# A change to a kernel

A Trainium2 kernel in Tile for eight cores. Each change is traced through the code before it is run; then its result is given, and at the end why.

## The inputs

From the reference program:

~~~python
kernel_name = 'mk_seq_postln_d1_jaxref_r4_9d5e8f'
~~~

The reference program's inputs, by name, type and shape, before any split over the cores:

~~~text
L0_attn_hidden_states: bfloat16 [1, 2048, 512]
L0_attn_Wq: bfloat16 [512, 2048]
L0_attn_bq: bfloat16 [2048]
L0_attn_Wcmp: bfloat16 [512, 1]
L0_attn_bcmp: bfloat16 [1]
L0_attn_Wk: bfloat16 [512, 128]
L0_attn_bk: bfloat16 [128]
L0_attn_Wv: bfloat16 [512, 128]
L0_attn_bv: bfloat16 [128]
L0_attn_Wlk: bfloat16 [512, 2048]
L0_attn_blk: bfloat16 [2048]
L0_attn_Wlv: bfloat16 [512, 2048]
L0_attn_blv: bfloat16 [2048]
L0_attn_qn_w: bfloat16 [128]
L0_attn_kn_w: bfloat16 [128]
L0_attn_Wo: bfloat16 [2048, 512]
L0_attn_bo: bfloat16 [512]
L0_ffn_gate_w: bfloat16 [16, 512]
L0_ffn_expert_bias: bfloat16 [16]
L0_ffn_w1: bfloat16 [16, 512, 352]
L0_ffn_w2: bfloat16 [16, 352, 512]
L0_ffn_w3: bfloat16 [16, 512, 352]
L0_ffn_sw1: bfloat16 [512, 704]
L0_ffn_sw2: bfloat16 [704, 512]
L0_ffn_sw3: bfloat16 [512, 704]
~~~

## The kernel

This version passes the check below.

~~~python
from concourse import mybir
import concourse.bass as bass
import numpy as np
import ml_dtypes
A = mybir.AluOpType
ACT = mybir.ActivationFunctionType
X = mybir.AxisListType.X
BF = mybir.dt.bfloat16
F = mybir.dt.float32
ALL = ("core_a", "core_b", "hbm")
RG = [list(range(8))]
NEG = -1e30
NT = 16
NA = 14
def input_shard_spec():
    col = (None, ALL)
    return {
        "L0_attn_Wq": col,
        "L0_attn_Wlk": col,
        "L0_attn_Wlv": col,
        "L0_attn_bq": (ALL,),
        "L0_attn_blk": (ALL,),
        "L0_attn_blv": (ALL,),
    }
def _tables():
    half = 32
    inv = 1.0 / 10000.0 ** (np.arange(half, dtype=np.float32) * np.float32(2.0 / 64))
    inv = inv.astype(np.float32)
    def cs(pos):
        ang = pos.astype(np.float32)[..., None] * inv
        c, s = np.cos(ang), np.sin(ang)
        cc = np.concatenate([c, c], -1)
        ss = np.concatenate([-s, s], -1)
        return cc, ss
    p = np.arange(128)[:, None]
    cc, ss = cs(np.arange(NT)[None, :] * 128 + p)
    ce, se = cs((np.arange(4)[None, :] * 128 + p + 1) * 4 - 1)
    return cc, ss, ce, se
def kernel(tc, ins, outs):
    nc = tc.nc
    out = outs[0][:]
    bf = ml_dtypes.bfloat16
    g = {k[3:]: v[:] for k, v in ins.items()}
    x = g["attn_hidden_states"][0]
    def inline(a, name):
        return nc.inline_tensor(np.ascontiguousarray(a), name=name)
    ccn, ssn, cen, sen = _tables()
    q_ = np.arange(128)[:, None]
    k_ = np.arange(128)[None, :]
    mprev = np.where(k_ >= q_, 0.0, NEG)
    mcur = np.where(k_ <= q_, 0.0, NEG)
    cmask = np.where(np.arange(32)[None, :] * 4 + 3 <= q_, 0.0, NEG)
    bmask = (q_ // 4 == np.arange(32)[None, :]).astype(np.float32)
    e0 = np.zeros((128, 128)); e0[0] = 1.0
    ident = np.eye(128)
    cb = np.concatenate([ident, 0.5 * ident, e0, mprev, mcur, cmask, bmask], 1).astype(bf)
    cb_d = inline(cb, "cb")
    tabd = inline(np.stack([ccn, ssn], 2).astype(np.float32), "tab")
    tabed = inline(np.stack([cen, sen], 2).astype(np.float32), "tabe")
    idf_d = inline(np.eye(128, dtype=np.float32), "idf")
    pid = nc.sync.partition_id()
    tt, ts = nc.vector.tensor_tensor, nc.vector.tensor_scalar
    def collective(o, i, **kw):
        with tc.collective(replica_groups=RG, shared_outs=[o], sems=1) as cc:
            (r,) = cc.sems
            n = cc.remote_dma_broadcast_einops(o, i, remote_sem=r, **kw)
            cc.wait_inc(r, n, acquire=[o])
    with (
        tc.sbuf_pool(name="keep", bufs=1) as K,
        tc.sbuf_pool(name="kwk", bufs=2) as KW,
        tc.tile_pool(name="dr", bufs=1, space=bass.MemoryType.DRAM) as DR,
        tc.psum_pool(name="ps", bufs=1) as PS,
    ):
        def pR(shape, dt=F):
            return PS.tile(shape, dt, tag="R", bufs=3, name="pR")
        def pS(shape, dt=F):
            return PS.tile(shape, dt, tag="S", bufs=2, name="pS")
        def pQ(shape, dt=F):
            return PS.tile(shape, dt, tag="Q", bufs=2, name="pQ")
        def pL(shape, dt=F):
            return PS.tile(shape, dt, tag="L", bufs=1, name="pL")
        cbt = K.tile([128, cb.shape[1]], BF, name="cbt")
        ide, idh, e0t = cbt[:, 0:128], cbt[:, 128:256], cbt[:, 256:384]
        mloc, cmk, bmk = cbt[:, 384:640], cbt[:, 640:672], cbt[:, 672:704]
        idf = K.tile([128, 128], F, name="idf")
        mhalf = K.tile([128, 8], F, name="mhalf")
        wo = K.tile([128, 16, 512], BF, name="wo")
        w1a = K.tile([128, 4, 2816], BF, name="w1a")
        w3a = K.tile([128, 4, 2816], BF, name="w3a")
        w2a = K.tile([128, NA, 512], BF, name="w2a")
        s1 = K.tile([128, 4, 704], BF, name="s1")
        s3 = K.tile([128, 4, 704], BF, name="s3")
        s2 = K.tile([128, 6, 512], BF, name="s2")
        rctx = [K.tile([128, 8, 256], BF, name=f"rctx{r}") for r in range(2)]
        xres = K.tile([128, 2, 512], BF, name="xres")
        bot = K.tile([128, 512], BF, name="bot")
        gw = K.tile([16, 512], BF, name="gw")
        gwT = K.tile([128, 4, 16], F, name="gwT")
        eb = K.tile([128, 16], BF, name="eb")
        x1, x1T, cwb = [], [], []
        def post_tiles(P, r):
            x1.append(P.tile([128, 512], F, name=f"x1_{r}"))
            x1T.append(P.tile([128, 4, 128], BF, name=f"x1T{r}"))
            cwb.append(P.tile([128, 16, 128], BF, name=f"cwb{r}"))
        post_tiles(K, 0)
        cwd = [DR.tile([16, 128], BF, name=f"cwd{r}") for r in range(2)]
        w2v = g["ffn_w2"].rearrange("e h d -> (e h) d").rearrange("(k p) d -> p k d", p=128)
        def layernorm(o, s):
            st6 = KW.tile([128, 6], F, tag="st6", name="st6")
            mv = KW.tile([128, 2], F, tag="mv", name="mv")
            rs = KW.tile([128, 1], F, tag="rs", name="rs")
            nc.vector.bn_stats(out=st6[:], in_=s)
            nc.vector.bn_aggr(out=mv[:], in_=st6[:])
            ts(out=rs[:], in0=mv[:, 1:2], scalar1=1e-5, scalar2=None, op0=A.add)
            nc.gpsimd.tensor_tensor(out=rs[:], in0=rs[:], in1=mhalf[:, 0:1], op=A.pow)
            ts(out=o, in0=s, scalar1=mv[:, 0:1], scalar2=rs[:], op0=A.subtract, op1=A.mult)
        def post(r):
            p = pR([128, 512]) if r else pQ([128, 512])
            for R_ in range(8):
                for h in range(2):
                    nc.tensor.matmul(p[:], lhsT=rctx[r][:, R_, 128 * h:128 * h + 128], rhs=wo[:, 2 * R_ + h], start=(R_ == 0 and h == 0), stop=False)
                if R_ % 2:
                    yield
            nc.tensor.matmul(p[:], lhsT=e0t, rhs=bot[:], start=False, stop=True)
            sres = KW.tile([128, 512], F, tag="sres", bufs=1, name="sres")
            tt(out=sres[:], in0=p[:], in1=xres[:, r], op=A.add)
            layernorm(x1[r][:], sres[:])
            yield
            pt = pR([128, 4, 128])
            for k in range(4):
                nc.tensor.transpose(pt[:, k], x1[r][:, 128 * k:128 * k + 128], idf[:])
            x1Tf = KW.tile([128, 4, 128], F, tag="x1Tf", bufs=1, name="x1Tf")
            nc.scalar.copy(out=x1T[r][:], in_=pt[:])
            nc.vector.tensor_copy(out=x1Tf[:], in_=pt[:])
            yield
            pg = pR([128, 16])
            for k in range(4):
                nc.tensor.matmul(pg[:], lhsT=x1Tf[:, k], rhs=gwT[:, k], start=(k == 0), stop=(k == 3))
            sc = KW.tile([128, 16], F, tag="sc", name="sc")
            ts(out=sc[:], in0=pg[:], scalar1=-80.0, scalar2=-1.0, op0=A.max, op1=A.mult)
            nc.scalar.activation(out=sc[:], in_=sc[:], func=ACT.Exp)
            ts(out=sc[:], in0=sc[:], scalar1=1.0, scalar2=None, op0=A.add)
            nc.vector.reciprocal(out=sc[:], in_=sc[:])
            sb = KW.tile([128, 16], F, tag="sb", name="sb")
            tt(out=sb[:], in0=sc[:], in1=eb[:], op=A.add)
            gp = KW.tile([128, 8], F, tag="gp", name="gp")
            nc.vector.memset(gp[:], NEG)
            nc.vector.reduce_max(out=gp[:, 0:4], in_=sb[:].rearrange("p (a b) -> p a b", b=4), axis=X)
            t8 = KW.tile([128, 8], F, tag="t8", name="t8")
            nc.vector.max(out=t8[:], in_=gp[:])
            gm = KW.tile([128, 4], F, tag="gm", name="gm")
            ts(out=gm[:], in0=gp[:, 0:4], scalar1=t8[:, 1:2], scalar2=None, op0=A.is_ge)
            ts(out=gm[:], in0=gm[:], scalar1=1e30, scalar2=NEG, op0=A.mult, op1=A.add)
            sb4 = sb[:].rearrange("p (a b) -> p a b", b=4)
            tt(out=sb4, in0=sb4, in1=gm[:].unsqueeze(2).to_broadcast([128, 4, 4]), op=A.add)
            t82 = KW.tile([128, 8], F, tag="t82", name="t82")
            nc.vector.max(out=t82[:], in_=sb[:])
            den = KW.tile([128, 1], F, tag="den", name="den")
            cw = KW.tile([128, 16], F, tag="cw", name="cw")
            nc.vector.scalar_tensor_tensor(out=cw[:], in0=sb[:], scalar=t82[:, 3:4], in1=sc[:], op0=A.is_ge, op1=A.mult, accum_out=den[:])
            nc.vector.reciprocal(out=den[:], in_=den[:])
            ts(out=cw[:], in0=cw[:], scalar1=den[:], scalar2=None, op0=A.mult)
            yield
            pcw = pR([16, 128])
            nc.tensor.transpose(pcw[:], cw[:], idf[:])
            cwT = KW.tile([16, 128], BF, tag="cwT", name="cwT")
            nc.vector.tensor_copy(out=cwT[:], in_=pcw[:])
            nc.sync.dma_start(out=cwd[r][:], in_=cwT[:])
            nc.sync.dma_start(out=cwb[r][:], in_=cwd[r][:].partition_broadcast(128))
        with (
            tc.sbuf_pool(name="att", bufs=1) as T,
            tc.sbuf_pool(name="wk", bufs=2) as W,
        ):
            wqkv = T.tile([128, 4, 768], BF, name="wqkv")
            wkv = T.tile([128, 4, 256], BF, name="wkv")
            wc = T.tile([128, 4, 1], BF, name="wc")
            brow = T.tile([128, 768 + 256], BF, name="brow")
            wn = T.tile([128, 2, 128], BF, name="wn")
            wn2 = T.tile([128, 2, 2, 64], F, name="wn2")
            ckT = T.tile([128, 512], BF, name="ckT")
            cv = T.tile([128, 4, 128], BF, name="cv")
            ctxT = [T.tile([128, 8, 256], BF, name=f"ctxT{r}") for r in range(2)]
            psp_bufs = [T.tile([128, 2, 512], BF, name=f"psp{i}") for i in range(2)]
            xv = x.rearrange("(t p) d -> p t d", p=128)
            xn, tabs, ft = [None] * 4, [None] * 4, [None] * NT
            def load_chunk(c):
                s4 = slice(4 * c, 4 * c + 4)
                xn[c] = W.tile([128, 4, 512], BF, tag="xn", bufs=2, name="xn")
                nc.sync.dma_start(out=xn[c][:], in_=xv[:, s4])
            def load_tab(c):
                tabs[c] = W.tile([128, 4, 2, 64], F, tag="tab", bufs=2, name="tab")
                nc.sync.dma_start(out=tabs[c][:], in_=tabd[:][:, 4 * c:4 * c + 4])
            nc.vector.memset(mhalf[:], -0.5)
            nc.gpsimd.memset(brow[:], 0.0)
            nc.scalar.dma_start(out=cbt[:], in_=cb_d[:])
            load_chunk(0)
            nc.scalar.dma_start(out=wc[:], in_=g["attn_Wcmp"].rearrange("(k p) o -> p k o", p=128))
            nc.scalar.dma_start(out=idf[:], in_=idf_d[:])
            for i, (n, w) in enumerate((("bq", "Wq"), ("blk", "Wlk"), ("blv", "Wlv"))):
                nc.sync.dma_start(out=wqkv[:, :, 256 * i:256 * i + 256], in_=g["attn_" + w].rearrange("(k p) d -> p k d", p=128))
            nc.scalar.dma_start(out=wn[:, 0], in_=g["attn_qn_w"].partition_broadcast(128))
            nc.scalar.dma_start(out=wn[:, 1], in_=g["attn_kn_w"].partition_broadcast(128))
            for i, n in enumerate(("bq", "blk", "blv")):
                nc.scalar.dma_start(out=brow[0:1, 256 * i:256 * i + 256], in_=g["attn_" + n].unsqueeze(0))
            load_tab(0)
            for i, n in enumerate(("k", "v")):
                nc.sync.dma_start(out=wkv[:, :, 128 * i:128 * i + 128], in_=g["attn_W" + n].rearrange("(k p) d -> p k d", p=128))
            for i, n in enumerate(("k", "v")):
                nc.sync.dma_start(out=brow[0:1, 768 + 128 * i:768 + 128 * i + 128], in_=g["attn_b" + n].unsqueeze(0))
            tabe = T.tile([128, 4, 2, 64], F, name="tabe")
            nc.sync.dma_start(out=tabe[:], in_=tabed[:])
            load_chunk(1)
            load_tab(1)
            nc.gpsimd.memset(bot[:], 0.0)
            for i in range(2):
                nc.gpsimd.tensor_copy(out=wn2[:, i, 0], in_=wn[:, i, 0:64])
                nc.gpsimd.tensor_copy(out=wn2[:, i, 1, 0:32], in_=wn[:, i, 32:64])
                nc.gpsimd.tensor_copy(out=wn2[:, i, 1, 32:64], in_=wn[:, i, 0:32])
            def fold(t):
                c, tl = t // 4, t % 4
                ft[t] = W.tile([128, 2, 2, 64], F, tag="ft", bufs=3, name="ft")
                nc.gpsimd.tensor_tensor(out=ft[t][:], in0=tabs[c][:, tl].unsqueeze(1).to_broadcast([128, 2, 2, 64]), in1=wn2[:], op=A.mult)
            xT = [None] * 4
            def load_late(i):
                if i == 0:
                    nc.sync.dma_start(out=bot[0:1, :], in_=g["attn_bo"].unsqueeze(0))
                    nc.sync.dma_start(out=eb[:], in_=g["ffn_expert_bias"].partition_broadcast(128))
                    nc.sync.dma_start(out=gw[:], in_=g["ffn_gate_w"])
                    nc.sync.dma_start(out=wo[:], in_=g["attn_Wo"].rearrange("(k p) d -> p k d", p=128))
                    nc.sync.dma_start(out=xres[:, 0], in_=x[bass.ds(pid * 128, 128), :])
                    nc.sync.dma_start(out=xres[:, 1], in_=x[bass.ds(pid * 128 + 1024, 128), :])
                elif i == 1:
                    nc.sync.dma_start(out=s1[:], in_=g["ffn_sw1"].rearrange("(k p) h -> p k h", p=128))
                    nc.sync.dma_start(out=s3[:], in_=g["ffn_sw3"].rearrange("(k p) h -> p k h", p=128))
                    nc.sync.dma_start(out=s2[:, 0:5], in_=g["ffn_sw2"][0:640].rearrange("(k p) d -> p k d", p=128))
                    nc.sync.dma_start(out=s2[0:64, 5], in_=g["ffn_sw2"][640:704])
                    for e in range(8):
                        for d, s in ((w1a, "ffn_w1"), (w3a, "ffn_w3")):
                            nc.sync.dma_start(out=d[:, :, 352 * e:352 * e + 352], in_=g[s][e].rearrange("(k p) h -> p k h", p=128))
                    nc.sync.dma_start(out=w2a[:], in_=w2v[:, 0:NA])
            def chunk(c):
                xT[c] = W.tile([128, 4, 512], BF, tag="xT", bufs=2, name="xT")
                for t2 in range(2):
                    p = pR([128, 4, 256], BF)
                    for i in range(2):
                        for k in range(4):
                            nc.tensor.transpose(p[:, k, 128 * i:128 * i + 128], xn[c][:, 2 * t2 + i, 128 * k:128 * k + 128], ide)
                    if t2 == 0 or c == 0:
                        nc.vector.tensor_copy(out=xT[c][:, :, 256 * t2:256 * t2 + 256], in_=p[:])
                    else:
                        nc.scalar.copy(out=xT[c][:, :, 256:512], in_=p[:])
                    if t2 == 0:
                        yield
            def compress(c):
                pl = pR([128, 4])
                for t in range(4):
                    for k in range(4):
                        nc.tensor.matmul(pl[:, t:t + 1], lhsT=xT[c][:, k, 128 * t:128 * t + 128], rhs=wc[:, k, :], start=(k == 0), stop=(k == 3))
                L = W.tile([128, 4], F, tag="L", name="L")
                nc.vector.tensor_copy(out=L[:], in_=pl[:])
                yield
                plt = pR([4, 128])
                nc.tensor.transpose(plt[:], L[:], idf[:])
                LT = W.tile([4, 32, 4], F, tag="LT", name="LT")
                mg = W.tile([4, 32], F, tag="mg", name="mg")
                v = plt[:].rearrange("p (a b) -> p a b", b=4)
                nc.vector.reduce_max(out=mg[:], in_=v, axis=X)
                tt(out=LT[:], in0=v, in1=mg[:].unsqueeze(2).to_broadcast([4, 32, 4]), op=A.subtract)
                nc.scalar.activation(out=LT[:], in_=LT[:], func=ACT.Exp)
                yield
                nc.vector.reduce_sum(out=mg[:], in_=LT[:], axis=X)
                nc.vector.reciprocal(out=mg[:], in_=mg[:])
                tt(out=LT[:], in0=LT[:], in1=mg[:].unsqueeze(2).to_broadcast([4, 32, 4]), op=A.mult)
                yield
                pw = pR([128, 4])
                nc.tensor.transpose(pw[:], LT[:].rearrange("p a b -> p (a b)"), idf[0:4, 0:4])
                wt = W.tile([128, 4], F, tag="wt", name="wt")
                nc.vector.tensor_copy(out=wt[:], in_=pw[:])
                Ws = W.tile([128, 4, 32], BF, tag="Ws", name="Ws")
                tt(out=Ws[:], in0=bmk.unsqueeze(1).to_broadcast([128, 4, 32]), in1=wt[:].unsqueeze(2).to_broadcast([128, 4, 32]), op=A.mult)
                yield
                pe = pR([128, 4, 128])
                for k in range(4):
                    for t in range(4):
                        nc.tensor.matmul(pe[:, k, 32 * t:32 * t + 32], lhsT=xn[c][:, t, 128 * k:128 * k + 128], rhs=Ws[:, t, :], start=True, stop=True)
                ET = W.tile([128, 4, 128], BF, tag="ET", name="ET")
                nc.scalar.copy(out=ET[:], in_=pe[:])
                yield
                p = pR([128, 256])
                for k in range(4):
                    nc.tensor.matmul(p[:], lhsT=ET[:, k], rhs=wkv[:, k, :], start=(k == 0), stop=False)
                nc.tensor.matmul(p[:], lhsT=e0t, rhs=brow[:, 768:1024], start=False, stop=True)
                sE = W.tile([128, 1], F, tag="sE", name="sE")
                j = W.tile([128, 128], BF, tag="junk", name="junk")
                nc.scalar.activation(out=j[:], in_=p[:, 0:128], func=ACT.Square, accum_out=sE[:])
                AE = W.tile([128, 64], F, tag="AE", name="AE")
                BE = W.tile([128, 64], F, tag="BE", name="BE")
                AEb = W.tile([128, 128], BF, tag="AEb", name="AEb")
                if c == 0:
                    tt(out=tabe[:], in0=tabe[:], in1=wn2[:, 1].unsqueeze(1).to_broadcast([128, 4, 2, 64]), op=A.mult)
                tt(out=AE[:], in0=p[:, 0:64], in1=tabe[:, c, 0], op=A.mult)
                tt(out=BE[:, 0:32], in0=p[:, 32:64], in1=tabe[:, c, 1, 0:32], op=A.mult)
                tt(out=BE[:, 32:64], in0=p[:, 0:32], in1=tabe[:, c, 1, 32:64], op=A.mult)
                tt(out=AEb[:, 0:64], in0=AE[:], in1=BE[:], op=A.add)
                tt(out=AEb[:, 64:128], in0=p[:, 64:128], in1=wn[:, 1, 64:128], op=A.mult)
                nc.scalar.copy(out=cv[:, c], in_=p[:, 128:256])
                ts(out=sE[:], in0=sE[:], scalar1=1.0 / 128, scalar2=1e-6, op0=A.mult, op1=A.add)
                nc.gpsimd.tensor_tensor(out=sE[:], in0=sE[:], in1=mhalf[:, 0:1], op=A.pow)
                yield
                dgE = W.tile([128, 128], BF, tag="dgE", name="dgE")
                ts(out=dgE[:], in0=ide, scalar1=sE[:], scalar2=None, op0=A.mult)
                yield
                p2 = pR([128, 128])
                nc.tensor.matmul(p2[:], lhsT=AEb[:], rhs=dgE[:], start=True, stop=True)
                nc.scalar.copy(out=ckT[:, 128 * c:128 * c + 128], in_=p2[:])
            def gate_t():
                p = pR([128, 4, 16], BF)
                for k in range(4):
                    nc.tensor.transpose(p[:, k], gw[:, 128 * k:128 * k + 128], cbt[0:16, 0:16])
                nc.vector.tensor_copy(out=gwT[:], in_=p[:])
                yield
            qk = [None] * NT
            vv = [None] * NT
            st_ = {}
            def prepA(t):
                c, tl = t // 4, t % 4
                tk = slice(128 * tl, 128 * tl + 128)
                pq = pQ([128, 4, 128])
                for k in range(4):
                    nc.tensor.matmul(pq[:], lhsT=xT[c][:, k, tk], rhs=wqkv[:, k, 0:512], start=(k == 0), stop=False)
                nc.tensor.matmul(pq[:], lhsT=e0t, rhs=brow[:, 0:512], start=False, stop=True)
                pv = pR([128, 2, 128])
                for k in range(4):
                    nc.tensor.matmul(pv[:], lhsT=xT[c][:, k, tk], rhs=wqkv[:, k, 512:768], start=(k == 0), stop=False)
                nc.tensor.matmul(pv[:], lhsT=e0t, rhs=brow[:, 512:768], start=False, stop=True)
                st_["A", t] = (pq, pv)
            def square(t):
                pq, pv = st_["A", t]
                ss = W.tile([128, 4], F, tag="ss", bufs=2, name="ss")
                for i in range(4):
                    j = W.tile([128, 128], BF, tag="junk", name="junk")
                    nc.scalar.activation(out=j[:], in_=pq[:, i], func=ACT.Square, accum_out=ss[:, i:i + 1])
                vv[t] = W.tile([128, 2, 128], BF, tag="vv", bufs=7, name="vv")
                nc.scalar.copy(out=vv[t][:], in_=pv[:])
                st_["Q", t] = ss
            def rinv(t):
                ss = st_.pop(("Q", t))
                ts(out=ss[:, 0:2], in0=ss[:, 0:2], scalar1=128e-6, scalar2=None, op0=A.add)
                ts(out=ss[:, 2:4], in0=ss[:, 2:4], scalar1=1.0 / 128, scalar2=1e-6, op0=A.mult, op1=A.add)
                rr = W.tile([128, 4], F, tag="rr", name="rr")
                nc.gpsimd.tensor_tensor(out=rr[:], in0=ss[:], in1=mhalf[:, 0:4], op=A.pow)
                dg = W.tile([128, 4, 128], BF, tag="dg", bufs=3, name="dg")
                nc.gpsimd.tensor_tensor(out=dg[:], in0=ide.unsqueeze(1).to_broadcast([128, 4, 128]), in1=rr[:].unsqueeze(2).to_broadcast([128, 4, 128]), op=A.mult)
                st_["D", t] = dg
            def rope(t):
                pq, _ = st_.pop(("A", t))
                Aq = W.tile([128, 4, 64], F, tag="Aq", name="Aq")
                Bq = W.tile([128, 4, 64], F, tag="Bq", name="Bq")
                Ab = W.tile([128, 4, 128], BF, tag="Ab", bufs=3, name="Ab")
                P4 = pq[:].rearrange("p (a b) d -> p a b d", a=2)
                Cs, Ss = ft[t][:, :, 0], ft[t][:, :, 1]
                B4 = Bq[:].rearrange("p (a b) d -> p a b d", a=2)
                A4 = Aq[:].rearrange("p (a b) d -> p a b d", a=2)
                Ab4 = Ab[:].rearrange("p (a b) d -> p a b d", a=2)
                tt(out=A4, in0=P4[:, :, :, 0:64], in1=Cs.unsqueeze(2).to_broadcast([128, 2, 2, 64]), op=A.mult)
                tt(out=B4[:, :, :, 0:32], in0=P4[:, :, :, 32:64], in1=Ss[:, :, 0:32].unsqueeze(2).to_broadcast([128, 2, 2, 32]), op=A.mult)
                tt(out=B4[:, :, :, 32:64], in0=P4[:, :, :, 0:32], in1=Ss[:, :, 32:64].unsqueeze(2).to_broadcast([128, 2, 2, 32]), op=A.mult)
                tt(out=Ab4[:, :, :, 64:128], in0=P4[:, :, :, 64:128], in1=wn[:, :, 64:128].unsqueeze(2).to_broadcast([128, 2, 2, 64]), op=A.mult)
                nc.gpsimd.tensor_tensor(out=Ab[:, :, 0:64], in0=Aq[:], in1=Bq[:], op=A.add)
                st_["B", t] = Ab
            def prepB(t):
                Ab, dg = st_.pop(("B", t)), st_.pop(("D", t))
                pt = pR([128, 4, 128])
                for i in range(4):
                    nc.tensor.matmul(pt[:, i], lhsT=Ab[:, i], rhs=dg[:, i], start=True, stop=True)
                qk[t] = W.tile([128, 4, 128], BF, tag="qk", bufs=4, name="qk")
                nc.scalar.copy(out=qk[t][:], in_=pt[:])
            def score(t):
                Wd = 32 * (t + 1)
                lo = 0 if t > 0 else 1
                st = W.tile([128, 4], F, tag="st", bufs=3, name="st")
                psl = pL([128, 2, 256])
                for h in range(2):
                    nc.tensor.matmul(psl[:, h, 128 * lo:256], lhsT=ide, rhs=mloc[:, 128 * lo:256], start=True, stop=False)
                    if t > 0:
                        nc.tensor.matmul(psl[:, h, 0:128], lhsT=qk[t][:, h], rhs=qk[t - 1][:, 2 + h], start=False, stop=False)
                    nc.tensor.matmul(psl[:, h, 128:256], lhsT=qk[t][:, h], rhs=qk[t][:, 2 + h], start=False, stop=True)
                nml = W.tile([128, 2], F, tag="nml", name="nml")
                nc.vector.reduce_max(out=nml[:], in_=psl[:, :, 128 * lo:256], axis=X, negate=True)
                if Wd <= 256:
                    ps_ = pS([128, 2, 256])
                    pss = [ps_[:, h, 0:Wd] for h in range(2)]
                else:
                    pss = [pS([128, 512])[:, 0:Wd] for h in range(2)]
                for h in range(2):
                    nc.tensor.matmul(pss[h], lhsT=qk[t][:, h], rhs=ckT[:, 0:Wd], start=True, stop=False)
                    nc.tensor.matmul(pss[h][:, Wd - 32:Wd], lhsT=ide, rhs=cmk, start=False, stop=True)
                Pl = W.tile([128, 2, 256], BF, tag="Pl", name="Pl")
                for h in range(2):
                    nc.scalar.activation(out=Pl[:, h, 128 * lo:256], in_=psl[:, h, 128 * lo:256], func=ACT.Exp, bias=nml[:, h:h + 1], accum_out=st[:, h:h + 1])
                tv = W.tile([128, 2, 8], F, tag="tv", name="tv")
                nms = W.tile([128, 2], F, tag="nms", name="nms")
                for h in range(2):
                    nc.vector.max(out=tv[:, h], in_=pss[h])
                ts(out=nms[:], in0=tv[:, :, 0], scalar1=-1e29, scalar2=-1.0, op0=A.max, op1=A.mult)
                es = W.tile([128, 2, 512], BF, tag="es", name="es")
                st_["S", t] = (st, pss, tv, nms, es, Pl)
            def exps(t):
                st, pss, tv, nms, es, Pl = st_["S", t]
                Wd = 32 * (t + 1)
                for h in range(2):
                    nc.scalar.activation(out=es[:, h, 0:Wd], in_=pss[h], func=ACT.Exp, bias=nms[:, h:h + 1])
            def select(t):
                st, pss, tv, nms, es, Pl = st_.pop(("S", t))
                Wd = 32 * (t + 1)
                Ps = psp_bufs[t % 2]
                for h in range(2):
                    nc.vector.scalar_tensor_tensor(out=Ps[:, h, 0:Wd], in0=pss[h], scalar=tv[:, h, 7:8], in1=es[:, h, 0:Wd], op0=A.is_ge, op1=A.mult, accum_out=st[:, 2 + h:3 + h])
                ts(out=st[:], in0=st[:], scalar1=1e-9, scalar2=None, op0=A.max)
                rc = W.tile([128, 4], F, tag="rc", name="rc")
                nc.vector.reciprocal(out=rc[:], in_=st[:])
                dg = W.tile([128, 4, 128], BF, tag="dga", name="dga")
                nc.gpsimd.tensor_tensor(out=dg[:], in0=idh.unsqueeze(1).to_broadcast([128, 4, 128]), in1=rc[:].unsqueeze(2).to_broadcast([128, 4, 128]), op=A.mult)
                st_["P", t] = (Pl, Ps, dg)
            def trans(t):
                Pl, Ps, dg = st_.pop(("P", t))
                nb = (32 * (t + 1) + 127) // 128
                lo = 0 if t > 0 else 1
                ptl = pR([128, 2, 2, 128])
                for h in range(2):
                    for b in range(lo, 2):
                        nc.tensor.matmul(ptl[:, h, b], lhsT=Pl[:, h, 128 * b:128 * b + 128], rhs=dg[:, h], start=True, stop=True)
                PTl = W.tile([128, 2, 2, 128], BF, tag="PTl", name="PTl")
                nc.scalar.copy(out=PTl[:, :, lo:2], in_=ptl[:, :, lo:2])
                PTs = W.tile([128, 2, 4, 128], BF, tag="PTs", name="PTs")
                if nb <= 2:
                    p_ = pR([128, 2, 2, 128])
                    pts = [p_[:, 0], p_[:, 1]]
                else:
                    pts = [pR([128, 4, 128]) for h in range(2)]
                for h in range(2):
                    for b in range(nb):
                        nc.tensor.matmul(pts[h][:, b], lhsT=Ps[:, h, 128 * b:128 * b + 128], rhs=dg[:, 2 + h], start=True, stop=True)
                if nb <= 2:
                    nc.vector.tensor_copy(out=PTs[:, :, 0:nb], in_=p_[:, :, 0:nb])
                else:
                    nc.vector.tensor_copy(out=PTs[:, 0, 0:nb], in_=pts[0][:, 0:nb])
                    nc.scalar.copy(out=PTs[:, 1, 0:nb], in_=pts[1][:, 0:nb])
                st_["T", t] = (PTl, PTs)
            def pv_(t):
                PTl, PTs = st_.pop(("T", t))
                nb = (32 * (t + 1) + 127) // 128
                lo = 0 if t > 0 else 1
                pc = pR([128, 2, 128])
                for h in range(2):
                    ops = [(vv[t - 1 + b][:, h], PTl[:, h, b]) for b in range(lo, 2)]
                    ops += [(cv[:, b], PTs[:, h, b]) for b in range(nb)]
                    for i, (l, r) in enumerate(ops):
                        nc.tensor.matmul(pc[:, h], lhsT=l, rhs=r, start=(i == 0), stop=(i == len(ops) - 1))
                nc.scalar.copy(out=ctxT[t // 8][:, t % 8], in_=pc[:].rearrange("p a b -> p (a b)"))
            starts = {-4: [lambda: compress(0)], 9: [gate_t], 11: [lambda: post(0)]}
            for c in range(1, 4):
                starts.setdefault(4 * c - 7, []).append(lambda c=c: chunk(c))
                starts.setdefault(4 * c - 6, []).append(lambda c=c: compress(c))
            active = []
            def side():
                for a_ in list(active):
                    if next(a_, StopIteration) is StopIteration:
                        active.remove(a_)
            def ok(t):
                return 0 <= t < NT
            with tc.manual_schedule(engines={mybir.EngineType.PE, mybir.EngineType.Activation, mybir.EngineType.DVE, mybir.EngineType.Pool}):
                for _ in chunk(0):
                    pass
                for s in range(-4, NT + 1):
                    active += [f() for f in starts.get(s, [])]
                    if s in (0, 4):
                        load_tab(s // 4 + 2)
                        load_late(s // 4)
                    if s in (-1, 3):
                        load_chunk(s // 4 + 3)
                    if s == -4:
                        for b in psp_bufs:
                            nc.gpsimd.memset(b[:], 0.0)
                    if s == 9:
                        collective(rctx[0][:], ctxT[0][:], rearrange="R P S F -> S P R F")
                    if ok(s + 3):
                        square(s + 3)
                    if s < 0:
                        side()
                    if ok(s + 1):
                        score(s + 1)
                    if ok(s + 3):
                        rinv(s + 3)
                    if ok(s - 1):
                        pv_(s - 1)
                    if ok(s + 1):
                        exps(s + 1)
                    if ok(s):
                        trans(s)
                    side()
                    if ok(s + 2):
                        prepB(s + 2)
                    if ok(s + 3):
                        rope(s + 3)
                    if ok(s + 1):
                        select(s + 1)
                    side()
                    if ok(s + 4):
                        prepA(s + 4)
                        fold(s + 4)
                while active:
                    side()
                collective(rctx[1][:], ctxT[1][:], rearrange="R P S F -> S P R F")
        with (
            tc.sbuf_pool(name="ffn", bufs=1) as T,
            tc.sbuf_pool(name="fwk", bufs=2) as W,
        ):
            post_tiles(T, 1)
            w2b = T.tile([128, 44 - NA, 512], BF, name="w2b")
            w1b = T.tile([128, 4, 2816], BF, name="w1b")
            w3b = T.tile([128, 4, 2816], BF, name="w3b")
            og = [wo[:, 8 * r:8 * r + 8, :] for r in range(2)]
            yo = [T.tile([128, 512], BF, name=f"yo{r}") for r in range(2)]
            def lw2(a, b):
                nc.sync.dma_start(out=w2b[:, a - NA:b - NA], in_=w2v[:, a:b])
            lw2(14, 18)
            lw2(18, 22)
            for e in range(8):
                for d, s in ((w1b, "ffn_w1"), (w3b, "ffn_w3")):
                    nc.sync.dma_start(out=d[:, :, 352 * e:352 * e + 352], in_=g[s][8 + e].rearrange("(k p) h -> p k h", p=128))
                if e % 2 == 0:
                    a = 22 + 11 * e // 4
                    b = 22 + 11 * (e + 2) // 4
                    lw2(a, b)
            tiles = [("s", j, 64 if j == 5 else 128) for j in range(6)] + [("e", j, 128) for j in range(44)]
            batches = [tiles[0:4], tiles[4:6]] + [tiles[6 + 4 * i:10 + 4 * i] for i in range(11)]
            def cw_regions(j0, n):
                res = []
                for j in range(j0, j0 + n):
                    a = 128 * j
                    while a < 128 * j + 128:
                        e = a // 352
                        b = min(352 * (e + 1), 128 * j + 128)
                        if a == 128 * j and b == a + 128 and res and res[-1][2] == e and res[-1][1] == (0, 128) and res[-1][0][1] == j - j0:
                            res[-1][0][1] += 1
                        else:
                            lo_, hi_ = a - 128 * j, b - 128 * j
                            for c0_, c1_ in ([(32, 64), (64, 128)] if lo_ == 32 else [(lo_, hi_)]):
                                res.append(([j - j0, j - j0 + 1], (c0_, c1_), e))
                        a = b
                return res
            def ffn(r, hook):
                py = pL([128, 512])
                pend = None
                def second(bt, hh, first, last):
                    for i, (kd, j, m) in enumerate(bt):
                        w = s2[0:m, j] if kd == "s" else (w2a[:, j] if j < NA else w2b[:, j - NA])
                        nc.tensor.matmul(py[:], lhsT=hh[0:m, i], rhs=w, start=(first and i == 0), stop=(last and i == len(bt) - 1))
                for bi, bt in enumerate(batches):
                    n = len(bt)
                    pa, pb = pS([128, 4, 128]), pQ([128, 4, 128])
                    for i, (kd, j, m) in enumerate(bt):
                        wa, wb, off = (s1, s3, 0) if kd == "s" else (w1a, w3a, 0) if j < 22 else (w1b, w3b, 22)
                        c0 = 128 * (j - off)
                        for w, pp in ((wa, pa), (wb, pb)):
                            for k in range(4):
                                nc.tensor.matmul(pp[0:m, i], lhsT=w[:, k, c0:c0 + m], rhs=x1T[r][:, k], start=(k == 0), stop=(k == 3))
                    sa = W.tile([128, 4, 128], BF, tag="sa", name="sa")
                    hh = W.tile([128, 4, 128], BF, tag="hh", bufs=3, name="hh")
                    regs = [(slice(0, 128), slice(0, n))] if bt[-1][2] == 128 else [(slice(0, 128), slice(0, n - 1)), (slice(0, 64), slice(n - 1, n))]
                    for a, b in regs:
                        nc.scalar.activation(out=sa[a, b], in_=pa[a, b], func=ACT.Silu)
                        tt(out=hh[a, b], in0=pb[a, b], in1=sa[a, b], op=A.mult)
                    if bt[0][0] == "e":
                        for (ta, tb), (pa_, pb_), e in cw_regions(bt[0][1], n):
                            v = hh[pa_:pb_, ta:tb]
                            tt(out=v, in0=v, in1=cwb[r][pa_:pb_, e].unsqueeze(1).to_broadcast([pb_ - pa_, tb - ta, 128]), op=A.mult)
                    if pend is not None:
                        second(*pend, first=(bi == 1), last=False)
                    pend = (bt, hh)
                    if hook is not None and bi >= 2:
                        next(hook, None)
                second(*pend, first=False, last=True)
                s = KW.tile([128, 512], F, tag="sres", bufs=1, name="sres")
                tt(out=s[:], in0=py[:], in1=x1[r][:], op=A.add)
                layernorm(yo[r][:], s[:])
            def store(r):
                collective(og[r], yo[r][:], repeat="R P F -> S P R F")
                nc.sync.dma_start(out=out[0, 1024 * r:1024 * r + 1024].rearrange("(c p) d -> p c d", p=128), in_=og[r])
            hook = post(1)
            ffn(0, hook)
            for _ in hook:
                pass
            store(0)
            ffn(1, None)
            store(1)
~~~

## The check

Each version is built for the chip and then run in the instruction-level simulator with its race detector on. The run must end, and the outputs must be finite and agree with the reference within bounds. A version can fail by a data race, a semaphore race, a deadlock, NaN or inf, wrong values, a read of memory that it has not written, or a refusal by the build. The simulator fills memory that was never written with NaN and refuses most reads of bytes that still belong to an earlier tile. Tile gives a tile its slot at its first write; tiles of one tag take their slots in the order in which the code first writes them, while other ready work may be reordered; a deadlock over slots is found when the kernel is built.

## Change 1, to the kernel above

~~~diff
--- before.py
+++ after.py
@@ -329,7 +329,7 @@
                 for k in range(4):
                     nc.tensor.matmul(pq[:], lhsT=xT[c][:, k, tk], rhs=wqkv[:, k, 0:512], start=(k == 0), stop=False)
                 nc.tensor.matmul(pq[:], lhsT=e0t, rhs=brow[:, 0:512], start=False, stop=True)
-                pv = pR([128, 2, 128])
+                pv = pL([128, 2, 128])
                 for k in range(4):
                     nc.tensor.matmul(pv[:], lhsT=xT[c][:, k, tk], rhs=wqkv[:, k, 512:768], start=(k == 0), stop=False)
                 nc.tensor.matmul(pv[:], lhsT=e0t, rhs=brow[:, 512:768], start=False, stop=True)
@@ -430,17 +430,23 @@
                 for h in range(2):
                     for b in range(lo, 2):
                         nc.tensor.matmul(ptl[:, h, b], lhsT=Pl[:, h, 128 * b:128 * b + 128], rhs=dg[:, h], start=True, stop=True)
-                PTl = W.tile([128, 2, 2, 128], BF, tag="PTl", name="PTl")
-                nc.scalar.copy(out=PTl[:, :, lo:2], in_=ptl[:, :, lo:2])
-                PTs = W.tile([128, 2, 4, 128], BF, tag="PTs", name="PTs")
                 if nb <= 2:
                     p_ = pR([128, 2, 2, 128])
                     pts = [p_[:, 0], p_[:, 1]]
                 else:
+                    p_ = None
                     pts = [pR([128, 4, 128]) for h in range(2)]
                 for h in range(2):
                     for b in range(nb):
                         nc.tensor.matmul(pts[h][:, b], lhsT=Ps[:, h, 128 * b:128 * b + 128], rhs=dg[:, 2 + h], start=True, stop=True)
+                st_["C", t] = (ptl, p_, pts)
+            def tcopy(t):
+                ptl, p_, pts = st_.pop(("C", t))
+                nb = (32 * (t + 1) + 127) // 128
+                lo = 0 if t > 0 else 1
+                PTl = W.tile([128, 2, 2, 128], BF, tag="PTl", name="PTl")
+                PTs = W.tile([128, 2, 4, 128], BF, tag="PTs", name="PTs")
+                nc.scalar.copy(out=PTl[:, :, lo:2], in_=ptl[:, :, lo:2])
                 if nb <= 2:
                     nc.vector.tensor_copy(out=PTs[:, :, 0:nb], in_=p_[:, :, 0:nb])
                 else:
@@ -458,7 +464,7 @@
                     for i, (l, r) in enumerate(ops):
                         nc.tensor.matmul(pc[:, h], lhsT=l, rhs=r, start=(i == 0), stop=(i == len(ops) - 1))
                 nc.scalar.copy(out=ctxT[t // 8][:, t % 8], in_=pc[:].rearrange("p a b -> p (a b)"))
-            starts = {-4: [lambda: compress(0)], 9: [gate_t], 11: [lambda: post(0)]}
+            starts = {-4: [lambda: compress(0)], 9: [gate_t], 12: [lambda: post(0)]}
             for c in range(1, 4):
                 starts.setdefault(4 * c - 7, []).append(lambda c=c: chunk(c))
                 starts.setdefault(4 * c - 6, []).append(lambda c=c: compress(c))
@@ -485,30 +491,31 @@
                     if s == 9:
                         collective(rctx[0][:], ctxT[0][:], rearrange="R P S F -> S P R F")
                     if ok(s + 3):
-                        square(s + 3)
-                    if s < 0:
-                        side()
+                        rinv(s + 3)
+                    if ok(s - 1):
+                        tcopy(s - 1)
                     if ok(s + 1):
                         score(s + 1)
+                    if s < 0 or s > 11:
+                        side()
+                    if ok(s + 2):
+                        prepB(s + 2)
+                    if ok(s + 1):
+                        exps(s + 1)
                     if ok(s + 3):
-                        rinv(s + 3)
+                        rope(s + 3)
+                    side()
+                    if ok(s + 4):
+                        fold(s + 4)
+                        prepA(s + 4)
+                        square(s + 4)
+                    side()
                     if ok(s - 1):
                         pv_(s - 1)
                     if ok(s + 1):
-                        exps(s + 1)
+                        select(s + 1)
                     if ok(s):
                         trans(s)
-                    side()
-                    if ok(s + 2):
-                        prepB(s + 2)
-                    if ok(s + 3):
-                        rope(s + 3)
-                    if ok(s + 1):
-                        select(s + 1)
-                    side()
-                    if ok(s + 4):
-                        prepA(s + 4)
-                        fold(s + 4)
                 while active:
                     side()
                 collective(rctx[1][:], ctxT[1][:], rearrange="R P S F -> S P R F")
~~~

### Trace

1. The hunks in order:
   - `prepA`: `pv` moves from tag R (3 banks) to tag L (1 bank).
   - `trans`: split. PSUM tiles `ptl`, `p_`, `pts` go through `st_["C", t]` to the new `tcopy`, which allocates `PTl` and `PTs`.
   - `starts`: `post(0)` moves from step 11 to 12.
   - Loop body: the order becomes rinv(s+3), tcopy(s-1), score(s+1), side if s<0 or s>11, prepB(s+2), exps(s+1), rope(s+3), side, fold/prepA/square(s+4), side, pv_(s-1), select(s+1), trans(s).

2. Names and producers.
   - `rinv(t)` pops `("Q", t)`, set by `square(t)` in step t-4 and popped in step t-3.
   - `rope(t)` pops `("A", t)` in step t-3, after square has read it in t-4, and `ft[t]` comes from fold in t-4.
   - `prepB(t)` in step t-2 pops B and D, both made in t-3.
   - `score(t)` in step t-1 reads `qk[t]` from t-2 and `qk[t-1]` from t-3.
   - `select(t)` in t-1 follows score and exps of the same step. `trans(t)` in step t pops `("P", t)`.
   - `tcopy(t)` in t+1 pops C, and `pv_(t)`, later in t+1, pops T.
   - Edges: at s=-4 only fold/prepA/square(0) run. s=-3 has rinv(0) and rope(0), s=-2 prepB(0), s=-1 score(0) and select(0), s=0 trans(0). At s=16 tcopy(15) and then pv_(15) run. Every pop has its push.

3. Does the single L bank lock up? In step s, `psl` for s+1 is written by PE, then read by `reduce_max` on DVE and by the two Exp activations inside `score`. Then `pv` for s+4 is written and read by `nc.scalar.copy(out=vv[t][:], in_=pv[:])` in the `square` call directly behind `prepA`. The next step's `psl` follows. All readers of each L tile stand in the code before the next tile's first write, and need nothing from it, so the one slot hands over in order. `rope` unpacks `pq, _` and never touches `pv` again. The later `py = pL(...)` comes after the loop. Banks remain 3+2+2+1 = 8.

4. Does R run out, now that trans keeps its tiles into the next step?
   - For t=8, nb = (288+127)//128 = 3, so `ptl`, `pts[0]` and `pts[1]` fill all three slots until `tcopy(8)` at s=9.
   - Between them in the code stand the `starts` line (which creates generators without running them), DMA loads, the collective at s=9 and `rinv`. None calls `pR`.
   - After `tcopy` come `score` (tags L and S), then side or `prepB` with R.
   - On entry to `trans(8)`, the latest R tile is `pc`, copied by ACT at the end of `pv_`.
   - Side generators must not hold R over a yield. In `compress`, `pl`, `plt`, `pw`, `pe` and `p` each have their readers before the next yield. So do chunk's `p`, gate_t's `p`, and post's `pt`, `pg` and `pcw`. `post(0)` keeps its accumulator in Q.
   - For t=15, nb = 4, again three slots, freed by tcopy at s=16. No wait points to later code.

5. Q: in step s, `rope(s+3)` frees pq(s+3) before `prepA(s+4)`. At s=12, `post(0)` takes a Q slot in the first side, while pq(15) awaits `rope(15)` later in that step. That makes two tiles for two slots, and no prepA follows, since the last is t=15 at s=11. PE may stand on the collective there; `rope(15)` on DVE and Pool does not depend on that matmul.

6. S: both `pS` tiles of score(s+1) are last read by `select(s+1)` in the same step, before the next score.

7. Is `vv` with `bufs=7` still enough? `square(s+4)` now precedes `pv_(s-1)`, which reads vv[s-2] and vv[s-1]. Live tiles at that write are s-2 through s+4, exactly 7. vv[s-3] was last read by `pv_(s-2)` in step s-1. At s=10: tiles 8 to 14, and vv[7] was released after pv_(8) at s=9. The count fits with none to spare.

8. Other rings with reordered uses:
   - `dga` (2): select(s+1) writes while dga(s) awaits trans(s). dga(s-1) ended with trans(s-1), so two are live.
   - `Pl` (2): Pl(s) and Pl(s+1) are live; Pl(s-1) is finished.
   - `psp_bufs[t % 2]`: select(s+1) overwrites the buffer that trans(s-1) read a step earlier, and trans(s) uses the other. The tracked write-after-read closes it.
   - `ss` (2), `dg` (3), `Ab` (3), `ft` (3), `qk` (4): two or three live at most.
   - `PTl`, `PTs` (2): written and consumed within one step.

9. Do the side jobs still finish in time? There are three sides for s<0, two for s=0 to 11. `compress(0)` has 8 parts: three at s=-4, three at -3, two at -2. Its `ckT` is ready for score(0) at s=-1, and its read of xn[0] (part 5, at s=-3) precedes `load_chunk(2)` at s=-1. compress(1) ends at s=0, and score(4) is at s=3. compress(2), from s=2, ends at s=5 before score(8) at s=7. compress(3) ends at s=9 before score(12) at s=11. chunk(1) finishes at s=-3 before prepA(4) at s=0; chunk(2) at s=1 before prepA(8) at s=4. xT[0], reused at s=1, was last read by prepA(3) at s=-1.

10. Collectives: at s=9 the first sends ctxT[0], whose last part is `pv_(7)` at s=8, earlier in code. rctx[0] is read from s=12 on. `post(0)` has 8 parts, done by s=14. gwT is written at s=9. The second collective follows pv_(15).

11. Operands: the moved copies keep their engines. ACT and DVE read PSUM, and Pool still sees only SBUF. `pv` is one accumulation group alone in its bank, with `start=(k == 0)` clearing the bits as the Trainium skill's PSUM page requires. In `tcopy`, lo=1 for t=0 matches what trans wrote; columns of `Ps` beyond Wd stay zero from the memsets at s=-4. Values do not change.

12. No fault is found. The riskiest accesses are the three R banks held across the step boundary, closed by `tcopy(s - 1)` standing before any `pR` call, and the seven `vv` tiles, closed by pv_(s-2) having ended a step earlier. The forecast is a pass.

Verdict before the run: it passes the check (chance of passing: 90 in 100).

### Result

The version passed the check.

## Why change 1 passed

A near version deadlocked:

~~~text
concourse.bass_interp.DeadlockException: Deadlock detected!
Tile pR_2245 (needed by I-2246, InstMatmult from kernel.py::138) is waiting for a slot of tag 'R' of pool 'ps' (bufs=3); all of that tag's slots are held by pR_2230, pR_2235, pR_2236.
Tile pQ_2511 (needed by I-2516, InstMatmult from kernel.py::575) is waiting for a slot of tag 'Q' of pool 'ps' (bufs=2); all of that tag's slots are held by pQ_2445, pQ_2483.
If the tiles on a line above must be live at the same time, raise bufs= for their tag or give some of them another tag.
Core 0, ins I-2247, InstMatmult from kernel.py::138 deadlocked waiting for instruction I-2246, InstMatmult from kernel.py::138 to start in instruction I-2247
[cut]
~~~

From that version to this one:

~~~diff
--- before.py
+++ after.py
@@ -491,6 +491,4 @@
                     if s == 9:
                         collective(rctx[0][:], ctxT[0][:], rearrange="R P S F -> S P R F")
-                    if s < 0 or s > 11:
-                        side()
                     if ok(s + 3):
                         rinv(s + 3)
@@ -499,4 +497,6 @@
                     if ok(s + 1):
                         score(s + 1)
+                    if s < 0 or s > 11:
+                        side()
                     if ok(s + 2):
                         prepB(s + 2)
~~~

It could most easily break at tag R (bufs=3). For t ≥ 8, `trans` leaves `ptl` and two `pts` tiles uncopied, so all three slots stay held into the next step until `tcopy` reads them. No R tile whose readers hold up the copies of `tcopy` may therefore be first written between `trans(s)` and `tcopy(s)` in the next step. The order here keeps that: `rinv`, `tcopy(s - 1)`, `score`, and only then `if s < 0 or s > 11: side()`.

The near version has that `side()` ahead of `rinv` and `tcopy`. Post(0), started at s=12, runs three parts a step, so part 7, with `pg = pR([128, 16])`, falls in the first side of s=14, before `tcopy(13)` frees anything. The message fits: an R tile waits while pR_2230, pR_2235 and pR_2236 hold every slot. Line 138 of the kernel is the matmul that writes `pg` in `post`, so the waiter is `pg`. The last `trans` before that part is `trans(13)`, with nb = 4, and the message's numbers fit it: room for four matmuls between pR_2230 and pR_2235, and for eight between pR_2236 and pR_2245. The copies that would free them come later in the code. The loop stands in `tc.manual_schedule` over PE, ACT, DVE and Pool, and part 7 puts its read of `pg` on DVE and the Exp of `sc` on ACT ahead of those copies. With that order kept, the copies wait for `pg` and `pg` waits for the copies. The Q line is likely a consequence.

The starting kernel copied these tiles inside `trans`. The deciding rule comes from the check's slot rule and the message, not a skill page.

The trace in hindsight. Step 4 decided it: three R slots held from `trans` to `tcopy`, with no `pR` call between. Recounts agree: nb is 3 at t=8 and 4 at t=15, seven `vv` tiles are live at s=10 (8 to 14), compress and post have 8 parts each, and post(0) ends at s=14. Step 4 did not single out the moved `s > 11` side, though it places side after `tcopy` and `score`. The result settles the `vv` margin of step 7 and the L and Q hand-overs of steps 3 and 5; no run on a chip is shown.

To carry over. When a change leaves PSUM tiles uncopied across a loop step, count the slots they hold and, where they hold every slot of the tag, check that no generator or call writing that tag, with readers that hold up the copies that free them, stands in the code before those copies.
